# A change to a kernel

A Trainium2 kernel in raw Bass. Each change is traced through the code before it is run; then its result is given, and at the end why.

## The inputs

From the reference program:

~~~python
kernel_name = 'mk_xattn_ffn_d1_seqx_r2_6088c4'
~~~

The reference program's inputs, by name, type and shape:

~~~text
x: float32 [2, 2048, 512]
ctx_1024: float32 [2, 128, 512]
mask_Bx1xSxS2_fk0: float32 [2, 1, 2048, 128]
L0_xattn_wq_w: float32 [512, 512]
L0_xattn_wq_b: float32 [512]
L0_xattn_wk_w: float32 [512, 512]
L0_xattn_wk_b: float32 [512]
L0_xattn_wv_w: float32 [512, 512]
L0_xattn_wv_b: float32 [512]
L0_xattn_wo_w: float32 [512, 512]
L0_xattn_wo_b: float32 [512]
L0_ffn_w_freq_real: float32 [512, 512]
L0_ffn_w_freq_imag: float32 [512, 512]
L0_ffn_bias: float32 [512]
~~~

## The kernel

This version passes the check below. Parts that the changes do not touch are left out, as marked.

~~~python
from contextlib import ExitStack
import concourse.bass as bass
from concourse import mybir
ALU = mybir.AluOpType
ACT = mybir.ActivationFunctionType
AX = mybir.AxisListType
F32 = mybir.dt.float32
F32R = mybir.dt.float32r
F16 = mybir.dt.float16
D = 512
NB = 2
S = 2048
KEYS = 128
CH = 256
NC = NB * S // CH
NS = 4 * NC
V0, V1 = 2, NS + 16
NEG = 1e9
MASK_SCALE = 1e-9 / 32.0 ** 0.5 / 8.0
EPS = 1e-5
NX = 7
NM = 4
NT = 2
NZ = 3
NO = 8
SQ = 8.0
SO = 16.0
def plan():
    fills, slots, held = [], {}, []
    lead = [("W1", 0), ("CT", 0), ("CT", 1), ("K", 0), ("ST", 0), ("Q", 0, 0), ("Q", 0, 1), ("S", 0),
            ("W1", 1), ("Q", 0, 2), ("S", 1), ("K", 1), ("Q", 0, 3), ("ST", 1), ("Q", 1, 0), ("S", 2),
            ("Q", 1, 1), ("Q", 1, 2), ("Q", 1, 3)]
    front = []
    for f in lead:
        if f[0] == "S":
            front += [("S", f[1], 0), ("S", f[1], 1)]
        else:
            front.append(("G", len(fills)))
            fills.append(f)
    early = {
        2: [("V", 0), ("ST", 2)], 3: [("V", 1)],
        4: [("U", 0)], 5: [("U", 1)], 6: [("U", 2)], 7: [("U", 3)],
        8: [("M", 0)], 9: [("M", 1)], 10: [("M", 2)], 11: [("M", 3)],
    }
    queries = {2: [(2, 0), (2, 1)], 3: [(2, 2)], 4: [(2, 3), (3, 0)], 5: [(3, 1)], 6: [(3, 2), (3, 3)]}
    for v in range(V0, V1):
        c, r = divmod(v, 4)
        mid = {
            0: [("WO", c - 2, 0)],
            1: [("WO", c - 2, 1)],
            2: [("FF", c - 3, 0)],
            3: [("FF", c - 3, 1)],
        }[r]
        mid = [f for f in mid if 0 <= f[1] < NC] + early.get(v, [])
        late = [("Q",) + f for f in queries.get(v, [divmod(v + 9, 4)]) if f[0] < NC]
        base = len(fills)
        fills += mid + late
        mids = list(range(base, base + len(mid)))
        lates = list(range(base + len(mid), len(fills)))
        items = []
        if 0 <= v - 2 < NS:
            items += [("PT", v - 2, 0), ("PT", v - 2, 1)]
        items += [("G", n) for n in mids]
        if 0 <= v + 1 < NS:
            items += [("S", v + 1, 0), ("S", v + 1, 1)]
        if 0 <= v - 3 < NS:
            items += [("PV", v - 3)]
        items += [("G", n) for n in lates]
        slots[v] = (items, held, mids)
        held = lates
    return fills, front, slots
def stats_slot(c, t):
    return 3 + t if c == 4 else 4 * (c - 4) + 2 + t
def small_slot(c):
    return 2 if c == 3 else 4 * (c - 3)
def hi_slot(c):
    return 3 if c == 3 else 5 if c == 4 else 4 * (c - 3)
def lo_slot(c):
    return 3 if c == 3 else 4 * (c - 3) + 2
def bo_slot(c):
    return c + 5 if c < 5 else 4 * (c - 3) + 3
def build(nc, x, xt, ctx_in, mask, wq, bq, wk, bk, wv, bv, wo, bo, lparts, tables, bf, eye, sums, pick, out):
    fills, front, slots = plan()
    at = {f: n for n, f in enumerate(fills)}
    with ExitStack() as stack:
        def sem(name):
            return stack.enter_context(nc.semaphore(name))
        base = 16512
        top = nc.sbuf_usable_end
        stack.enter_context(nc.sbuf_tensor("arena", [128, (top - base) // 4 - 16], F32))
        pos = [base]
        def sb(name, shape, dt, where=None):
            n = 2 if dt == F16 else 4
            for s in shape[1:]:
                n *= s
            n = (n + 31) // 32 * 32
            a = pos[0] if where is None else where
            if where is None:
                pos[0] += n
            assert a + n <= top, (name, a + n, top)
            return nc.alloc_sbuf_tensor_at(name, shape, dt, offset=a), a
        xs, _ = sb("xs", [128, NX, 2, D], F32)
        xtr, _ = sb("xtr", [128, NT, 4, CH], F32)
# ... lines 104 to 117 left out
        ks, _ = sb("ks", [128, 4, 4, NB, KEYS], F16)
        vs, _ = sb("vs", [128, NB, D], F32)
        ident, _ = sb("ident", [128, 128], F32)
        ms, _ = sb("ms", [128, NM, 2, KEYS], F32)
        zs, _ = sb("zs", [128, NZ, 2, 4, KEYS], F32)
        pt, a_pt = sb("pt", [128, 2, 4, CH], F32)
        rec, a_rec = sb("rec", [128, 2, CH], F32)
        rzb, _ = sb("rzb", [128, 2, 8, 32], F32)
        cn, a_cn = sb("cn", [128, 2, CH], F32)
        ch, a_ch = sb("ch", [128, 2, 4, CH], F16)
        cl, a_cl = sb("cl", [128, 2, 4, CH], F16)
# ... lines 129 to 175 left out
        bank = [stack.enter_context(nc.psum_tensor(f"bank{i}", [128, 512], F32)) for i in range(8)]
        A, PB, CX, G = bank[0:2], bank[2:4], bank[4], bank[5:8]
# ... lines 178 to 189 left out
        g_done, sc_done, pt_done, pv_done = (sem(n) for n in ("g_done", "sc_done", "pt_done", "pv_done"))
        g_hi, ex_done, pt_copied, ch_done = (sem(n) for n in ("g_hi", "ex_done", "pt_copied", "ch_done"))
        w_hi, w_sc, rc_done = sem("w_hi"), sem("w_sc"), sem("rc_done")
        h1_done, h2_done, st_done, wz_hi = (sem(n) for n in ("h1_done", "h2_done", "st_done", "wz_hi"))
        g_free, tt_done, eq_done, mn_done = (sem(n) for n in ("g_free", "tt_done", "eq_done", "mn_done"))
        rz_done, cn_done, s1_done, a1_done, s2_done, a2_done, w_lo = (
            sem(n) for n in ("rz_done", "cn_done", "s1_done", "a1_done", "s2_done", "a2_done", "w_lo"))
        u_done, wz_lo, l0_done, m_hi, m_lo, b_zero, l2_done, l_hi, o_lo = (sem(n) for n in ("u_done", "wz_lo", "l0_done", "m_hi", "m_lo", "b_zero", "l2_done", "l_hi", "o_lo"))
        p_l1, p_l2, p_zero = (sem(n) for n in ("p_l1", "p_l2", "p_zero"))
        p_const, p_ms, p_nb, p_cl, p_st, p_xb, p_r2, p_x1b, p_sm, l_done, p_rz = (
            sem(n) for n in ("p_const", "p_ms", "p_nb", "p_cl", "p_st", "p_xb", "p_r2", "p_x1b", "p_sm", "l_done", "p_rz"))
# ... lines 201 to 204 left out
        def tile_of(c, t):
            return 2 * c + t
# ... lines 207 to 209 left out
        def w_view(w):
            return w.rearrange("(k p) n -> p k n", p=128)
        def stack_head(eng, c, j):
            for k, src in enumerate((qh, ql, qh)):
                eng.dma_start(qs[c % 2][32 * k:32 * k + 32, :, j, :],
                              src[32 * j:32 * j + 32, c % 2, :, :]).then_inc(d_q[c % 2], 16)
        def stack_k(eng, between):
            for k in range(3):
                if k == 2:
                    eng.wait_ge(g_free, at["K", 1] + 1)
                else:
                    eng.wait_ge(g_hi, hi_count[at["K", 1]])
                src = kl if k == 2 else kh
                for j in range(4):
                    eng.dma_start(ks[32 * k:32 * k + 32, :, j, :, :],
                                  src[32 * j:32 * j + 32, :, :, :]).then_inc(d_ks, 16)
                between[k]()
        def row(v):
            return v.rearrange("(o n) -> o n", o=1).broadcast_to([128, D])
        block = stack.enter_context(nc.Block())
        @block.sync
        def _(sp):
            def load_x(c):
                if c >= NX:
                    sp.wait_ge(g_free, at["WO", c - NX, 1] + 1)
                sp.dma_start(xs[:, c % NX], x_d[:, c]).then_inc(d_x[c % NX], 16)
            def load_xt(c):
                if c == NT:
                    sp.wait_ge(l0_done, 1)
                elif c > NT:
                    sp.wait_ge(p_l1, c - NT)
                sp.dma_start(xtr[:, c % NT], xt[:, c]).then_inc(d_xt[c % NT], 16)
            def load_mask(c):
                if c >= NM:
                    sp.wait_ge(tt_done, 2 * (4 * (c - NM) + 3) + 2)
                sp.dma_start(ms[:, c % NM], m_d[:, c]).then_inc(d_m[c % NM], 16)
            def stack_q(c):
                sp.wait_ge(g_free, at["Q", c, 3] + 1)
                if c >= 2:
                    sp.wait_ge(sc_done, 2 * (4 * (c - 2) + 3) + 2)
                for j in range(4):
                    stack_head(sp, c, j)
            def turn_x1n(c, t):
                n = tile_of(c, t)
                if c == NC - 1:
                    sp.wait_ge(g_done, at["Q", c, 3] + 1)
                    sp.wait_ge(h2_done, n + 1)
                    sp.dma_start_transpose(lasth[:, t], x1nh[:, t]).then_inc(d_t2[t], 16)
                    sp.wait_ge(l2_done, t + 1)
                    sp.dma_start_transpose(lastl[:, t], x1nl[:, t]).then_inc(d_t2[t], 16)
                    return
                sp.wait_ge(p_l2, n + 1)
                if c >= 1:
                    sp.wait_ge(g_done, at["FF", c - 1, t] + 1)
                for src, dst in ((x1nh, x1h), (x1nl, x1l)):
                    sp.dma_start_transpose(dst[:, t], src[:, t]).then_inc(d_t2[t], 16)
            def store(c, t):
                n = tile_of(c, t)
                sp.wait_ge(g_free, at["FF", c, t] + 1)
                sp.dma_start(o_d[:, n], x1[:, n % NO, :]).then_inc(d_o[n % NO], 16)
            def load_parts(i):
                sp.dma_start(lp[:, 4 * i:4 * i + 4, :], lparts[:, 4 * i:4 * i + 4, :]).then_inc(d_lp[i], 16)
            def load_half(dst, w, i, done):
                n = slice(256 * i, 256 * i + 256)
                sp.dma_start(dst[:, :, n], w_view(w)[:, :, n]).then_inc(done[i], 16)
            load_half(wqs, wq, 0, d_wq)
            load_x(0)
            load_xt(0)
            sp.dma_start(ident[:], eye).then_inc(d_eye, 16)
            sp.dma_start(cxs[:], ctx_in.rearrange("b k d -> k b d")).then_inc(d_cx, 16)
            load_half(wks, wk, 0, d_wk)
# ... lines 281 to 304 left out
            for v in range(V0, V1):
                c, r = divmod(v, 4)
                if v == 5:
                    stack_q(2)
                if r == 0 and 0 <= c - 3 < NC - 1:
                    turn_x1n(c - 3, 1)
                if r == 0 and 3 <= c + 2 < NC:
                    load_mask(c + 2)
                if r == 0 and 0 <= c - 4 < NC:
                    store(c - 4, 1)
                if r == 0 and 5 <= c + 4 < NC:
                    load_xt(c + 4)
                if r == 3 and 0 <= c - 2 < NC - 1:
                    turn_x1n(c - 2, 0)
                if r in (1, 2) and c - 2 == NC - 1:
                    turn_x1n(c - 2, r - 1)
                if r == 3 and 5 <= c + 5 < NC:
                    load_x(c + 5)
                if r == 3 and 0 <= c - 3 < NC:
                    store(c - 3, 0)
                if r == 3 and 3 <= c + 2 < NC:
                    stack_q(c + 2)
            for i in range(NO):
                sp.wait_ge(d_o[i], 16 * len(range(i, 2 * NC, NO)))
        @block.tensor
        def _(pe):
            def split_mm(o, pairs):
                mm = []
                for (h, l), (m, n) in pairs:
                    mm += [(h, m), (h, n), (l, m)]
                for i, (a, b) in enumerate(mm):
                    last = pe.matmul(o, a, b, start=(i == 0), stop=(i == len(mm) - 1))
                return last
            def full_mm(o, pairs, first=True):
                for i, (a, b) in enumerate(pairs):
                    last = pe.matmul(o, a, b, start=(first and i == 0), stop=(i == len(pairs) - 1))
                return last
            def stat_rows(o, c):
                pe.wait_ge(p_st, c + 1)
                for t in range(2):
                    last = pe.transpose(o[:, 256 + 128 * t:384 + 128 * t], stok[:, c % 2, t], ident[:])
                return last
            def fill(n):
                kind, c, *rest = fills[n]
                f = rest[0] if rest else 0
                o = G[n % 3]
                if n >= 3:
                    pe.wait_ge(g_free, n - 2)
                if kind == "CT":
                    if c == 0:
                        pe.wait_ge(d_eye, 16)
                        pe.wait_ge(d_cx, 16)
                    for k in range(4):
                        last = pe.transpose(o[:, 128 * k:128 * k + 128], cxs[:, c, 128 * k:128 * k + 128], ident[:])
                elif kind == "K":
                    pe.wait_ge(d_wk[c], 16)
                    pe.wait_ge(g_free, at["CT", 1] + 1)
                    for i in range(2):
                        g = 128 * (2 * c + i)
                        last = full_mm(o[:, 256 * i:256 * i + 256],
                                       [(wks[:, k, g:g + 128], cxt[:, k]) for k in range(4)])
                elif kind == "W1":
                    n1 = slice(256 * c, 256 * c + 256)
                    if c == 0:
                        pe.wait_ge(d_sel, 3 * 16)
                    pe.matmul(o[:, 0:256], selb[:], bqb[:, n1], start=True, stop=False)
                    pe.wait_ge(w_lo, c + 1)
                    last = full_mm(o[:, 0:256], [(selh[:], w[:, k, n1]) for w in (wqh, wql) for k in range(4)], False)
                elif kind == "ST":
                    last = stat_rows(o, c)
                elif kind == "V":
                    pe.wait_ge(d_wv, 16)
                    last = full_mm(o[:], [(cxt[:, k, c, :], wvs[:, k, :]) for k in range(4)])
                elif kind == "U":
                    pe.wait_ge(l_done if c < 2 else l_hi, 6)
                    pe.wait_ge(d_tb, 16)
                    u, dt = divmod(c, 2)
                    for k in range(2):
                        pairs = []
                        for part in range(2):
                            lhs = lp[:, 4 * (2 * u + part), 256 * k + 128 * dt:256 * k + 128 * dt + 128]
                            pairs.append((lhs, tb[:, 2 * part + k, :]))
                        last = full_mm(o[:, 256 * k:256 * k + 256], pairs)
                elif kind == "M":
                    pe.wait_ge(g_free, at["U", 3] + 1)
                    for k in range(2):
                        last = full_mm(o[:, 256 * k:256 * k + 256],
                                       [(us[:, p, 128 * c:128 * c + 128], tb[:, p, :]) for p in (k, 2 + k)])
                elif kind == "Q":
                    pe.wait_ge(w_lo, f // 2 + 1)
                    if c == 0:
                        pe.wait_ge(l0_done, 1)
                    else:
                        pe.wait_ge(p_l1, c)
                    g = slice(128 * f, 128 * f + 128)
                    mm = []
                    for k in range(4):
                        mm += [(wqh[:, k, g], xth[:, c % 2, k]), (wql[:, k, g], xth[:, c % 2, k]),
                               (wqh[:, k, g], xtl[:, c % 2, k])]
                    for i, (a, b) in enumerate(mm):
                        pe.matmul(o[:, 0:256], a, b, start=(i == 0), stop=False)
                    pe.wait_ge(wz_lo, f // 2 + 1)
                    pe.wait_ge(st_done, c + 1)
                    last = pe.matmul(o[:, 0:256], wz[:, g], srow[:, c % 2], start=False, stop=True)
                    if f == 2 and 3 <= c + 1 < NC:
                        last = stat_rows(o, c + 1)
                elif kind == "WO":
                    pe.wait_ge(o_lo, 2)
                    pe.wait_ge(ch_done, 4 * c + 4)
                    pe.wait_ge(p_cl, 4 * c + 4)
                    g = slice(128 * f, 128 * f + 128)
                    last = split_mm(o[:], [((ch[:, c % 2, k, g], cl[:, c % 2, k, g]), (woh[:, k, :], wol[:, k, :]))
                                           for k in range(4)])
                elif kind == "FF":
                    pe.wait_ge(m_lo, 4)
                    pe.wait_ge(d_t2[f], 32 * (c + 1))
                    h, l = (lasth, lastl) if c == NC - 1 else (x1h, x1l)
                    last = split_mm(o[:], [((h[:, f, k, :], l[:, f, k, :]), (mh[:, k, :], ml[:, k, :]))
                                           for k in range(4)])
                last.then_inc(g_done, 1)
            def scores(s, t):
                n = 2 * s + t
                c, g = divmod(s, 4)
                if n >= 2:
                    pe.wait_ge(tt_done, n - 1)
                if c == 0:
                    pe.wait_ge(kb_hi, 4 * (g // 2 + 1))
                    pe.wait_ge(kb_lo, 4 * (g // 2 + 1))
                    pe.wait_ge(g_free, at["Q", 0, g] + 1)
                    tok = slice(128 * t, 128 * t + 128)
                    for j in range(4):
                        last = full_mm(A[n % 2][:, 128 * j:128 * j + 128],
                                       [(qh[:, 0, g, tok], kbd[:, 0, g, j, :]), (ql[:, 0, g, tok], kbd[:, 0, g, j, :]),
                                        (qh[:, 0, g, tok], kbd[:, 1, g, j, :])])
                    last.then_inc(sc_done, 1)
                    return
                if s == 4:
                    pe.wait_ge(d_ks, 12 * 16)
                if g == 0:
                    pe.wait_ge(d_q[c % 2], 12 * 16 * ((c + 1) // 2))
                for j in range(4):
                    last = pe.matmul(A[n % 2][:, 128 * j:128 * j + 128], qs[c % 2][0:96, g, j, 128 * t:128 * t + 128],
                                     ks[0:96, g, j, c // (NC // NB), :], start=True, stop=True)
                last.then_inc(sc_done, 1)
            def turn(s, f):
                n = 2 * s + f
                pe.wait_ge(ex_done, s + 1)
                if n >= 2:
                    pe.wait_ge(pt_copied, n - 1)
                for i in range(2):
                    for t in range(2):
                        a = 256 * i + 128 * t
                        last = pe.transpose(PB[f][:, a:a + 128], zs[:, s % NZ, t, 2 * f + i, :], ident[:])
                last.then_inc(pt_done, 1)
            def weigh(s):
                c, g = divmod(s, 4)
                b = c // (NC // NB)
                pe.wait_ge(pt_copied, 2 * s + 2)
                if s >= 1:
                    pe.wait_ge(cn_done, s)
                else:
                    pe.wait_ge(g_free, at["V", 0] + 1)
                pe.wait_ge(p_rz, s + 1)
                for t in range(2):
                    pe.transpose(CX[:, 256 + 128 * t:384 + 128 * t],
                                 rzb[:, s % 2, 4 * t:4 * t + 4, :], ident[:])
                for j in range(4):
                    h = 32 * (4 * g + j)
                    last = pe.matmul(CX[32 * j:32 * j + 32, 0:256], vs[:, b, h:h + 32],
                                     pt[:, s % 2, j, :], start=True, stop=True)
                last.then_inc(pv_done, 1)
            def zeros(count):
                for i in range(count):
                    pe.matmul(CX[:, 0:256], qh[:, 1, 0, 0:128], qh[:, 1, 1, :], start=True, stop=True)
            pe.wait_ge(p_zero, 3)
            zeros(28)
            for item in front + [i for v in range(V0, V1) for i in slots[v][0]]:
                if item[0] == "S":
                    scores(*item[1:])
                elif item[0] == "G":
                    if fills[item[1]] == ("K", 0):
                        zeros(10)
                    fill(item[1])
                elif item[0] == "PT":
                    turn(*item[1:])
                else:
                    weigh(item[1])
        @block.scalar
        def _(act):
            def stat_copy(src, c):
                if c == 0:
                    act.wait_ge(p_zero, 3)
                return act.copy(srow[0:64, c % 2], src[0:64, 256:512])
            def hi(n):
                kind, c, *rest = fills[n]
                if kind == "ST":
                    act.wait_ge(g_done, n + 1)
                    stat_copy(G[n % 3], c).then_inc(st_done, 1)
                if n not in hi_count:
                    return
                f = rest[0] if rest else 0
                src = G[n % 3]
                act.wait_ge(g_done, n + 1)
                if kind in ("U", "M"):
                    if c >= 2 or kind == "M":
                        act.wait_ge(g_free, (at[kind, c - 2] if c >= 2 else at["U", c + 2]) + 1)
                    last = act.copy(od[:, c % 2], src[:, 256:512])
                elif kind == "K":
                    if c == 0:
                        act.wait_ge(d_b, 16)
                    for i in range(2):
                        g = 2 * c + i
                        last = act.activation(kh[:, g].rearrange("p b k -> p (b k)"), src[:, 256 * i:256 * i + 256],
                                              ACT.Identity, bias=bkc[:, g:g + 1])
                elif kind == "W1":
                    last = act.copy(wz[:, 256 * c:256 * c + 256], src[:, 0:256])
                elif kind == "Q":
                    if f == 2 and 3 <= c + 1 < NC:
                        stat_copy(src, c + 1).then_inc(st_done, 1)
                    if f == 0 and c == 2:
                        act.wait_ge(sc_done, 8)
                    if f == 0 and c >= 3:
                        act.wait_ge(d_q[c % 2], 12 * 16 * ((c - 1) // 2))
                    last = act.copy(qh[:, c % 2, f, :], src[:, 0:256])
                last.then_inc(g_hi, 1)
            def high_m(c):
                act.wait_ge(g_free, at["M", c] + 1)
                act.activation(mh[:, c, :], mf[:], ACT.Identity, scale=SO / D).then_inc(m_hi, 1)
            def split_hi(c):
                act.wait_ge(d_xt[c % NT], 16 * (c // NT + 1))
                if c >= 2:
                    act.wait_ge(g_done, at["Q", c - 2, 3] + 1)
                act.copy(xth[:, c % 2], xtr[:, c % NT]).then_inc(h1_done, 1)
            def norm_hi2(c, t):
                n = tile_of(c, t)
                act.wait_ge(g_free, at["WO", c, t] + 1)
                if c >= 1:
                    act.wait_ge(d_t2[t], 32 * c)
                act.copy(x1nh[:, t], x1[:, n % NO, :]).then_inc(h2_done, 1)
            def exps(s, t):
                if t == 0:
                    act.wait_ge(p_nb, s + 1)
                for j in range(4):
                    z = zs[:, s % NZ, t, j, :]
                    i = 4 * t + j
                    last = act.activation(z, z, ACT.Exp, bias=nbias[:, s % 4, i:i + 1], scale=-NEG,
                                          accum_out=zsum[:, s % 4, i:i + 1])
                if t == 1:
                    last.then_inc(ex_done, 1)
            def copy_pt(s, f):
                act.wait_ge(pt_done, 2 * s + f + 1)
                if f == 0 and s >= 2:
                    act.wait_ge(pv_done, s - 1)
                act.copy(pt[:, s % 2, 2 * f:2 * f + 2, :], PB[f][:]).then_inc(pt_copied, 1)
            def copy_rec(s):
                act.wait_ge(pv_done, s + 1)
                act.copy(rec[:, s % 2, :], CX[:, 256:512]).then_inc(rc_done, 1)
            def ctx_hi(s):
                c, g = divmod(s, 4)
                act.wait_ge(cn_done, s + 1)
                if g == 0 and c >= 2:
                    act.wait_ge(g_done, at["WO", c - 2, 1] + 1)
                act.copy(ch[:, c % 2, g, :], cn[:, s % 2, :]).then_inc(ch_done, 1)
            act.dma_start(bkc[:], bk).then_inc(d_b, 16)
            act.dma_start(selh[:], sums).then_inc(d_sel, 16)
            act.dma_start(selb[:], pick).then_inc(d_sel, 16)
            act.wait_ge(b_zero, 1)
            act.dma_start(bqb[0:1, :], bq.rearrange("(o n) -> o n", o=1)).then_inc(d_sel, 16)
            def high_q(i):
                n = slice(256 * i, 256 * i + 256)
                act.wait_ge(d_wq[i], 16)
                act.activation(wqh[:, :, n], wqs[:, :, n], ACT.Identity, scale=SQ).then_inc(w_hi, 1)
# ... lines 577 to 579 left out
            hi(at["K", 0])
            hi(at["ST", 0])
            high_q(1)
            hi(at["Q", 0, 0])
# ... lines 584 to 590 left out
            hi(at["Q", 0, 3])
            hi(at["ST", 1])
            split_hi(2)
            hi(at["Q", 1, 0])
# ... lines 595 to 599 left out
            for v in range(V0, V1):
                c, r = divmod(v, 4)
                held, mids = slots[v][1:]
                if 0 <= v - 4 < NS:
                    copy_rec(v - 4)
                if 2 <= v - 1 < NS:
                    exps(v - 1, 0)
                if 0 <= v - 2 < NS:
                    copy_pt(v - 2, 0)
                    copy_pt(v - 2, 1)
                if v == 2:
                    act.wait_ge(d_wo, 16)
                    act.activation(wos[:], wos[:], ACT.Identity, scale=SO).then_inc(w_sc, 1)
                    act.wait_ge(w_sc, 1)
                    act.copy(woh[:], wos[:]).then_inc(w_hi, 1)
                if 2 <= v - 1 < NS:
                    exps(v - 1, 1)
                if 0 <= v - 4 < NS:
                    ctx_hi(v - 4)
                if 0 <= v - 9 < 4:
                    high_m(v - 9)
                for n in held + mids:
                    hi(n)
                if r == 1 and 0 <= c - 2 < NC:
                    norm_hi2(c - 2, 0)
                if r == 2 and 0 <= c - 2 < NC:
                    norm_hi2(c - 2, 1)
                for a in range(3, NC):
# ... lines 628 to 630 left out
        def _(dve):
            def lo(n):
                kind, c, *rest = fills[n]
                f = rest[0] if rest else 0
                src = G[n % 3]
                if n in hi_count:
                    dve.wait_ge(g_hi, hi_count[n])
                elif kind == "ST":
                    dve.wait_ge(st_done, c + 1)
                else:
                    dve.wait_ge(g_done, n + 1)
                if kind == "CT":
                    last = dve.tensor_copy(cxt[:, :, c], src[:].rearrange("p (k n) -> p k n", k=4))
                elif kind == "V":
                    dve.wait_ge(d_bv, 16)
                    last = dve.tensor_tensor(vs[:, c, :], src[:], bvb[:], ALU.add)
                elif kind == "U":
                    dve.wait_ge(o_lo, 2)
                    dve.bn_stats(stu[:], src[:, 0:256]).then_inc(u_done, 1)
                    dve.wait_ge(u_done, 2 * c + 1)
                    dve.bn_aggr(agu[:], stu[:]).then_inc(u_done, 1)
                    dve.wait_ge(u_done, 2 * c + 2)
                    for i, o in enumerate((ALU.add, ALU.subtract)):
                        last = dve.scalar_tensor_tensor(out=us[:, c, 256 * i:256 * i + 256], in0=src[:, 0:256],
                                                        scalar=agu[:, 0:1], in1=od[:, c % 2], op0=ALU.subtract, op1=o)
                elif kind == "M":
                    if c >= 1:
                        dve.wait_ge(m_lo, c)
                    for i, o in enumerate((ALU.add, ALU.subtract)):
                        last = dve.tensor_tensor(mf[:, 256 * i:256 * i + 256], src[:, 0:256], od[:, c % 2], o)
                elif kind == "K":
                    for i in range(2):
                        g = 2 * c + i
                        last = dve.scalar_tensor_tensor(
                            out=kl[:, g].rearrange("p b k -> p (b k)"), in0=src[:, 256 * i:256 * i + 256],
                            scalar=bkc[:, g:g + 1], in1=kh[:, g].rearrange("p b k -> p (b k)"),
                            op0=ALU.add, op1=ALU.subtract)
                elif kind == "W1":
                    z = wz[32:64, 256 * c:256 * c + 256]
                    dve.tensor_tensor(z, src[32:64, 0:256], z, ALU.subtract).then_inc(wz_lo, 1)
                    dve.wait_ge(wz_lo, c + 1)
                    dve.engine_nop().then_inc(g_free, 1)
                    return
                elif kind == "ST":
                    dve.engine_nop().then_inc(g_free, 1)
                    return
                elif kind == "Q":
                    last = dve.tensor_tensor(ql[:, c % 2, f, :], src[:, 0:256], qh[:, c % 2, f, :], ALU.subtract)
                elif kind == "WO":
                    n1 = tile_of(c, f)
                    dve.wait_ge(p_xb, n1 + 1)
                    if n1 >= NO:
                        dve.wait_ge(d_o[n1 % NO], 16 * (n1 // NO))
                    last = dve.scalar_tensor_tensor(out=x1[:, n1 % NO, :], in0=src[:], scalar=1.0 / SO,
                                                    in1=xs[:, c % NX, f, :], op0=ALU.mult, op1=ALU.add)
                elif kind == "FF":
                    n1 = tile_of(c, f)
                    dve.wait_ge(p_x1b, n1 + 1)
                    last = dve.scalar_tensor_tensor(out=x1[:, n1 % NO, :], in0=src[:], scalar=rs2[:, n1 % NO:n1 % NO + 1],
                                                    in1=x1[:, n1 % NO, :], op0=ALU.mult, op1=ALU.add)
                last.then_inc(g_free, 1)
            def low_m(c):
                dve.wait_ge(m_hi, c + 1)
                dve.scalar_tensor_tensor(out=ml[:, c, :], in0=mf[:], scalar=SO / D, in1=mh[:, c, :],
                                         op0=ALU.mult, op1=ALU.subtract).then_inc(m_lo, 1)
            def mask_mul(s, t):
                n = 2 * s + t
                c = s // 4
                dve.wait_ge(sc_done, n + 1)
                dve.wait_ge(p_ms, c + 1)
                if t == 0 and s >= NZ:
                    dve.wait_ge(pt_done, 2 * (s - NZ) + 2)
                dve.tensor_tensor(zs[:, s % NZ, t], A[n % 2][:].rearrange("p (h k) -> p h k", h=4),
                                  ms[:, c % NM, t, :].unsqueeze(1).broadcast_to([128, 4, KEYS]),
                                  ALU.mult).then_inc(tt_done, 1)
            def zero_to_neg(s):
                z = zs[:, s % NZ].rearrange("p t h k -> p (t h k)")
                dve.wait_ge(tt_done, 2 * s + 2)
                dve.scalar_tensor_tensor(out=z, in0=z, scalar=0.0, in1=z, op0=ALU.is_equal,
                                         op1=ALU.subtract).then_inc(eq_done, 1)
            def least(s):
                dve.wait_ge(eq_done, s + 1)
                dve.tensor_reduce(nmin[:, s % 4, :], zs[:, s % NZ].rearrange("p t h k -> p (t h) k"),
                                  AX.X, ALU.min).then_inc(mn_done, 1)
            def recip(s):
                dve.wait_ge(ex_done, s + 1)
                dve.reciprocal(rz[:, s % 4, :], zsum[:, s % 4, :]).then_inc(rz_done, 1)
            def ctx_norm(s):
                dve.wait_ge(rc_done, s + 1)
                if s >= 2:
                    dve.wait_ge(p_cl, s - 1)
                dve.tensor_tensor(cn[:, s % 2, :], CX[:, 0:256], rec[:, s % 2, :], ALU.mult).then_inc(cn_done, 1)
            def split_lo0():
                dve.wait_ge(h1_done, 1)
                dve.tensor_tensor(xtl[:, 0], xtr[:, 0], xth[:, 0], ALU.subtract).then_inc(l0_done, 1)
            def stats1(c, t):
                n = tile_of(c, t)
                if t == 0:
                    dve.wait_ge(d_x[c % NX], 16 * (c // NX + 1))
                    if c >= 2:
                        dve.wait_ge(p_st, c - 1)
                if n >= 2:
                    dve.wait_ge(a1_done, n - 1)
                dve.bn_stats(st1[:, t, :], xs[:, c % NX, t, :]).then_inc(s1_done, 1)
            def mean1(c, t):
                n = tile_of(c, t)
                dve.wait_ge(s1_done, n + 1)
                dve.bn_aggr(ag1[:, c % 2, t, :], st1[:, t, :]).then_inc(a1_done, 1)
            def fold(n):
                q, i = divmod(n, 3)
                o1, o2 = ((ALU.add, ALU.add), (ALU.subtract, ALU.add),
                          (ALU.add, ALU.subtract), (ALU.subtract, ALU.subtract))[q]
                a, b, o = ((0, 1, o1), (2, 3, o1), (0, 2, o2))[i]
                if i == 0:
                    dve.wait_ge(d_lp[q], 16)
                if i == 2:
                    dve.wait_ge(l_hi, n - 6)
                a, b = 4 * q + a, 4 * q + b
                dve.tensor_tensor(lp[:, a, :], lp[:, a, :], lp[:, b, :], o).then_inc(l_hi, 1)
            def last_lo2(t):
                n = tile_of(NC - 1, t)
                dve.wait_ge(h2_done, n + 1)
                dve.tensor_tensor(x1nl[:, t], x1[:, n % NO, :], x1nh[:, t], ALU.subtract).then_inc(l2_done, 1)
            def moments(c):
                for stats in (stats1, mean1):
                    for t in range(2):
                        stats(c, t)
            def spread_k(h):
                dve.wait_ge(p_kz, 1)
                dve.wait_ge(g_free, at["K", h] + 1)
                for j in range(4):
                    q = slice(32 * j, 32 * j + 32)
                    dve.tensor_copy(kbd[q, 1, 2 * h:2 * h + 2, j, :], kl[q, 2 * h:2 * h + 2, 0, :]).then_inc(kb_lo, 1)
            def stats2(c, t):
                n = tile_of(c, t)
                dve.wait_ge(g_free, at["WO", c, t] + 1)
                if n >= 2:
                    dve.wait_ge(p_r2, n - 1)
                dve.bn_stats(st2[:, t, :], x1[:, n % NO, :]).then_inc(s2_done, 1)
            def mean2(c, t):
                n = tile_of(c, t)
                dve.wait_ge(s2_done, n + 1)
                dve.bn_aggr(ag2[:, t, :], st2[:, t, :]).then_inc(a2_done, 1)
            def low_q(i):
                n = slice(256 * i, 256 * i + 256)
                dve.wait_ge(w_hi, i + 1)
                dve.scalar_tensor_tensor(out=wql[:, :, n], in0=wqs[:, :, n], scalar=SQ, in1=wqh[:, :, n],
                                         op0=ALU.mult, op1=ALU.subtract).then_inc(w_lo, 1)
            dve.memset(bqb[:], 0.0).then_inc(b_zero, 1)
            low_q(0)
# ... lines 781 to 787 left out
            spread_k(0)
            lo(at["ST", 0])
            lo(at["Q", 0, 0])
            lo(at["Q", 0, 1])
# ... lines 792 to 805 left out
            lo(at["Q", 0, 3])
            lo(at["ST", 1])
            moments(3)
            lo(at["Q", 1, 0])
# ... lines 810 to 812 left out
            for v in range(V0, V1):
# ... lines 814 to 818 left out
                if 0 <= v < NS:
                    zero_to_neg(v)
                if 0 <= v - 4 < NS:
                    ctx_norm(v - 4)
                if 0 <= v < NS:
                    least(v)
                if 0 <= v - 9 < 4:
                    low_m(v - 9)
                for n in held + mids:
                    lo(n)
                tasks = []
                tasks += [(stats1, mean1, a, t) for a in range(4, NC) for t in range(2) if stats_slot(a, t) == v]
                if r == 0 and 0 <= c - 2 < NC:
                    tasks.append((stats2, mean2, c - 2, 0))
                if r == 1 and 0 <= c - 2 < NC:
                    tasks.append((stats2, mean2, c - 2, 1))
                for stats, _, *ct in tasks:
                    stats(*ct)
                if 0 <= v - 2 < NS:
                    recip(v - 2)
                for _, mean, *ct in tasks:
                    mean(*ct)
                if c - 2 == NC - 1 and r < 2:
                    last_lo2(r)
                if v in (3, 4):
# ... lines 844 to 846 left out
        def _(pool):
            small = [0]
            def step(ins):
                small[0] += 1
                ins.then_inc(p_sm, 1)
                pool.wait_ge(p_sm, small[0])
            def stat_cols(c):
# ... lines 854 to 861 left out
                if c >= 2:
                    pool.wait_ge(st_done, c - 1)
                z = stok[:, c % 2, :, 0:64].rearrange("p t (u w) -> p t u w", u=2)[:, :, :, 0:2]
                step(pool.tensor_copy(z, h16[:].unsqueeze(2).broadcast_to([128, 2, 2, 2])))
                pool.tensor_tensor(stok[:, c % 2, :, 2:4], a, h16[:], ALU.subtract).then_inc(p_st, 1)
            def split_lo(c):
                pool.wait_ge(h1_done, c + 1)
                pool.tensor_tensor(xtl[:, c % 2], xtr[:, c % NT], xth[:, c % 2], ALU.subtract).then_inc(p_l1, 1)
            def add_bo(c, t):
                if c == 0 and t == 0:
                    pool.wait_ge(d_bb, 2 * 16)
                pool.wait_ge(a1_done, 2 * c + t + 1)
                z = xs[:, c % NX, t, :]
                pool.tensor_tensor(z, z, bob[:], ALU.add).then_inc(p_xb, 1)
            def rstd2(c, t):
                n = tile_of(c, t)
                pool.wait_ge(a2_done, n + 1)
                step(pool.tensor_scalar(ve2[:, t:t + 1], ag2[:, t, 1:2], EPS, SO * SO, ALU.add, ALU.mult))
                if n >= NO:
                    pool.wait_ge(g_free, at["FF", (n - NO) // 2, t] + 1)
                pool.tensor_tensor(rs2[:, n % NO:n % NO + 1], ve2[:, t:t + 1], half[:, 0, 0:1], ALU.pow).then_inc(p_r2, 1)
            def norm_lo2(c, t):
                n = tile_of(c, t)
                pool.wait_ge(h2_done, n + 1)
                pool.tensor_tensor(x1nl[:, t], x1[:, n % NO, :], x1nh[:, t], ALU.subtract).then_inc(p_l2, 1)
            def add_bf(c, t):
                n = tile_of(c, t)
                pool.wait_ge(s2_done, n + 1)
                if c == NC - 1:
                    pool.wait_ge(l2_done, t + 1)
                else:
                    pool.wait_ge(p_l2, n + 1)
                pool.wait_ge(p_r2, n + 1)
                z = x1[:, n % NO, :]
                pool.tensor_tensor(z, z, bfb[:], ALU.add).then_inc(p_x1b, 1)
            def scale_mask(c):
                pool.wait_ge(d_m[c % NM], 16 * (c // NM + 1))
                pool.wait_ge(p_st, c + 1)
                for t in range(2):
                    z = ms[:, c % NM, t]
                    last = pool.tensor_scalar(z, z, rs1[:, c % 4, t:t + 1], MASK_SCALE, ALU.mult, ALU.mult)
                last.then_inc(p_ms, 1)
            def bias(s):
                pool.wait_ge(mn_done, s + 1)
                if s >= 4:
                    pool.wait_ge(ex_done, s - 3)
                pool.tensor_scalar(nbias[:, s % 4, :], nmin[:, s % 4, :], NEG, None, ALU.mult).then_inc(p_nb, 1)
            def spread(s):
                pool.wait_ge(rz_done, s + 1)
                if s >= 2:
                    pool.wait_ge(pv_done, s - 1)
                pool.tensor_copy(rzb[:, s % 2], rz[:, s % 4, :].unsqueeze(2).broadcast_to([128, 8, 32])).then_inc(p_rz, 1)
            def ctx_lo(s):
                c, g = divmod(s, 4)
                pool.wait_ge(ch_done, s + 1)
                pool.tensor_tensor(cl[:, c % 2, g, :], cn[:, s % 2, :], ch[:, c % 2, g, :],
                                   ALU.subtract).then_inc(p_cl, 1)
            def fold(n):
                q, i = divmod(n, 3)
                o1, o2 = ((ALU.add, ALU.add), (ALU.subtract, ALU.add),
                          (ALU.add, ALU.subtract), (ALU.subtract, ALU.subtract))[q]
                a, b, o = ((0, 1, o1), (2, 3, o1), (0, 2, o2))[i]
                if i == 0:
                    pool.wait_ge(d_lp[q], 16)
                if i == 2:
                    pool.wait_ge(l_done, n)
                a, b = 4 * q + a, 4 * q + b
                pool.tensor_tensor(lp[:, a, :], lp[:, a, :], lp[:, b, :], o).then_inc(l_done, 1)
            def last_lo2(t):
                n = tile_of(NC - 1, t)
                pool.wait_ge(h2_done, n + 1)
                pool.tensor_tensor(x1nl[:, t], x1[:, n % NO, :], x1nh[:, t], ALU.subtract).then_inc(l2_done, 1)
            def low_o():
                pool.wait_ge(w_hi, 3)
                for i in range(2):
                    k = slice(2 * i, 2 * i + 2)
                    pool.tensor_tensor(wol[:, k], wos[:, k], woh[:, k], ALU.subtract).then_inc(o_lo, 1)
            def spread_k(h):
                pool.wait_ge(g_hi, hi_count[at["K", h]])
                for j in range(4):
                    q = slice(32 * j, 32 * j + 32)
                    pool.tensor_copy(kbd[q, 0, 2 * h:2 * h + 2, j, :],
                                     kh[q, 2 * h:2 * h + 2, 0, :]).then_inc(kb_hi, 1)
                    pool.wait_ge(kb_hi, 4 * h + j + 1)
# ... lines 946 to 973 left out
            for v in range(V0, V1):
                c, r = divmod(v, 4)
                if 0 <= v - 3 < NS:
                    spread(v - 3)
                for a in range(5, NC):
                    if small_slot(a) == v:
                        stat_cols(a)
                if r == 1 and 0 <= c - 3 < NC:
                    add_bf(c - 3, 0)
                    add_bf(c - 3, 1)
                if r == 1 and 0 <= c - 2 < NC:
                    rstd2(c - 2, 0)
                if r == 2 and 0 <= c - 2 < NC:
                    rstd2(c - 2, 1)
                if r == 2 and 0 <= c - 2 < NC - 1:
                    norm_lo2(c - 2, 0)
                if r == 3 and 0 <= c - 2 < NC - 1:
                    norm_lo2(c - 2, 1)
                if 0 <= v < NS:
                    bias(v)
                if 0 <= v - 4 < NS:
                    ctx_lo(v - 4)
                for a in (3, 4):
                    if small_slot(a) == v:
                        stat_cols(a)
                for a in range(NC):
                    if bo_slot(a) == v:
                        add_bo(a, 0)
                        add_bo(a, 1)
                if r == 0 and 2 <= c + 1 < NC:
                    scale_mask(c + 1)
                for a in range(3, NC):
# ... lines 1006 to 1009 left out
def frequencies():
    import numpy as np
    return np.concatenate([np.arange(0, D // 2, 2), np.arange(1, D // 2, 2)])
# ... lines 1013 to 1018 left out
    def four(m):
        return [m[np.ix_(p, p)].copy(), m[np.ix_(q, p)].copy(), m[np.ix_(p, q)].copy(), m[np.ix_(q, q)].copy()]
# ... lines 1021 to 1034 left out
def select_rows():
    import numpy as np
    sums, pick = np.zeros((128, 128), np.float16), np.zeros((128, 128), np.float32)
    sums[:, [0, 2, 32]] = -1.0
    pick[0, [1, 3, 33]] = SQ
    return sums, pick
def dft_tables():
    import numpy as np
    n = D // 2
    kj = np.outer(frequencies(), np.arange(n)) % D
    c, s = np.cos(2 * np.pi * kj / D), np.sin(2 * np.pi * kj / D)
    c[0] = 0.5
    s[0] = 1.0 - 2.0 * (np.arange(n) % 2)
    t = np.concatenate([c, s]).astype(np.float32).reshape(4, 128, n).transpose(1, 0, 2)
    return np.ascontiguousarray(t)
def kernel(x, ctx_1024, mask_Bx1xSxS2_fk0, L0_xattn_wq_w, L0_xattn_wq_b, L0_xattn_wk_w, L0_xattn_wk_b,
# ... lines 1051 to 1066 left out
    args = [nc.dram_tensor(n, a.shape, mybir.dt.from_np(a.dtype), kind="ExternalInput").ap()
            for n, a in arrays.items()]
    args.append(nc.dram_tensor("out_0", (NB, S, D), F32, kind="ExternalOutput").ap())
# ... lines 1070 to 1073 left out
~~~

## The check

Each version is built for the chip and then run in the instruction-level simulator with its race detector on. The run must end, and the outputs must be finite and agree with the reference within bounds. A version can fail by a data race, a semaphore race, a deadlock, NaN or inf, wrong values, a read of memory that it has not written, or a refusal by the build. The simulator fills memory that was never written with NaN and refuses most reads of bytes that still belong to an earlier tile. The race detector takes semaphore waits and drains, with what follows from them, as order. Queue order serves between TensorE's matmuls and transposes, except in the row-tile case below; on another engine it does not order a compute instruction's write after an earlier compute instruction's read, whatever the distance. It also counts as data races, when nothing orders them, two engines on one PSUM bank and 32-partition quadrant, reads included; two matmuls from different row tiles of one tiling mode into one bank and quadrant; and two Pool instructions in which different Q7 cores both read or both write the same 16 partitions, the cores being counted from each operand's start partition. A wait on an engine's compute instruction covers its earlier compute instructions. Most reads of SBUF or PSUM bytes last written under another tensor's name are refused, padding included.

## Change 1, to the kernel above

~~~diff
--- before.py
+++ after.py
@@ -26,7 +26,7 @@
 SQ = 8.0
 SO = 16.0
 def plan():
-    fills, slots, held = [], {}, []
+    fills, slots, held, turned = [], {}, [], {}
     lead = [("W1", 0), ("CT", 0), ("CT", 1), ("K", 0), ("ST", 0), ("Q", 0, 0), ("Q", 0, 1), ("S", 0),
             ("W1", 1), ("Q", 0, 2), ("S", 1), ("K", 1), ("Q", 0, 3), ("ST", 1), ("Q", 1, 0), ("S", 2),
             ("Q", 1, 1), ("Q", 1, 2), ("Q", 1, 3)]
@@ -52,23 +52,32 @@
             3: [("FF", c - 3, 1)],
         }[r]
         mid = [f for f in mid if 0 <= f[1] < NC] + early.get(v, [])
-        late = [("Q",) + f for f in queries.get(v, [divmod(v + 9, 4)]) if f[0] < NC]
+        late = []
+        for f in queries.get(v, [divmod(v + 9, 4)]):
+            if f[1] == 2 and 3 <= f[0] + 1 < NC:
+                late.append(("ST", f[0] + 1))
+            if f[0] < NC:
+                late.append(("Q",) + f)
+        if 0 <= v - 3 < NS and not late:
+            late.append(("R", v - 3))
         base = len(fills)
         fills += mid + late
         mids = list(range(base, base + len(mid)))
         lates = list(range(base + len(mid), len(fills)))
+        if 0 <= v - 3 < NS:
+            turned[v - 3] = len(fills) - 1
         items = []
+        if v % 2 == 0 and 0 <= v - 4 < NS:
+            items += [("PV", v - 4), ("PV", v - 3)]
         if 0 <= v - 2 < NS:
             items += [("PT", v - 2, 0), ("PT", v - 2, 1)]
         items += [("G", n) for n in mids]
         if 0 <= v + 1 < NS:
             items += [("S", v + 1, 0), ("S", v + 1, 1)]
-        if 0 <= v - 3 < NS:
-            items += [("PV", v - 3)]
         items += [("G", n) for n in lates]
         slots[v] = (items, held, mids)
         held = lates
-    return fills, front, slots
+    return fills, front, slots, turned
 def stats_slot(c, t):
     return 3 + t if c == 4 else 4 * (c - 4) + 2 + t
 def small_slot(c):
@@ -80,7 +89,7 @@
 def bo_slot(c):
     return c + 5 if c < 5 else 4 * (c - 3) + 3
 def build(nc, x, xt, ctx_in, mask, wq, bq, wk, bk, wv, bv, wo, bo, lparts, tables, bf, eye, sums, pick, out):
-    fills, front, slots = plan()
+    fills, front, slots, turned = plan()
     at = {f: n for n, f in enumerate(fills)}
     with ExitStack() as stack:
         def sem(name):
@@ -344,6 +353,12 @@
                 for t in range(2):
                     last = pe.transpose(o[:, 256 + 128 * t:384 + 128 * t], stok[:, c % 2, t], ident[:])
                 return last
+            step_of = {n: s for s, n in turned.items()}
+            def turn_rz(o, s):
+                pe.wait_ge(p_rz, s + 1)
+                for t in range(2):
+                    last = pe.transpose(o[:, 256 + 128 * t:384 + 128 * t], rzb[:, s % 2, 4 * t:4 * t + 4, :], ident[:])
+                return last
             def fill(n):
                 kind, c, *rest = fills[n]
                 f = rest[0] if rest else 0
@@ -406,8 +421,6 @@
                     pe.wait_ge(wz_lo, f // 2 + 1)
                     pe.wait_ge(st_done, c + 1)
                     last = pe.matmul(o[:, 0:256], wz[:, g], srow[:, c % 2], start=False, stop=True)
-                    if f == 2 and 3 <= c + 1 < NC:
-                        last = stat_rows(o, c + 1)
                 elif kind == "WO":
                     pe.wait_ge(o_lo, 2)
                     pe.wait_ge(ch_done, 4 * c + 4)
@@ -421,6 +434,8 @@
                     h, l = (lasth, lastl) if c == NC - 1 else (x1h, x1l)
                     last = split_mm(o[:], [((h[:, f, k, :], l[:, f, k, :]), (mh[:, k, :], ml[:, k, :]))
                                            for k in range(4)])
+                if n in step_of:
+                    last = turn_rz(o, step_of[n])
                 last.then_inc(g_done, 1)
             def scores(s, t):
                 n = 2 * s + t
@@ -460,17 +475,14 @@
                 c, g = divmod(s, 4)
                 b = c // (NC // NB)
                 pe.wait_ge(pt_copied, 2 * s + 2)
-                if s >= 1:
-                    pe.wait_ge(cn_done, s)
+                if s >= 2:
+                    pe.wait_ge(cn_done, s - s % 2)
                 else:
                     pe.wait_ge(g_free, at["V", 0] + 1)
-                pe.wait_ge(p_rz, s + 1)
-                for t in range(2):
-                    pe.transpose(CX[:, 256 + 128 * t:384 + 128 * t],
-                                 rzb[:, s % 2, 4 * t:4 * t + 4, :], ident[:])
+                o = slice(256 * (s % 2), 256 * (s % 2) + 256)
                 for j in range(4):
                     h = 32 * (4 * g + j)
-                    last = pe.matmul(CX[32 * j:32 * j + 32, 0:256], vs[:, b, h:h + 32],
+                    last = pe.matmul(CX[32 * j:32 * j + 32, o], vs[:, b, h:h + 32],
                                      pt[:, s % 2, j, :], start=True, stop=True)
                 last.then_inc(pv_done, 1)
             def zeros(count):
@@ -519,8 +531,6 @@
                 elif kind == "W1":
                     last = act.copy(wz[:, 256 * c:256 * c + 256], src[:, 0:256])
                 elif kind == "Q":
-                    if f == 2 and 3 <= c + 1 < NC:
-                        stat_copy(src, c + 1).then_inc(st_done, 1)
                     if f == 0 and c == 2:
                         act.wait_ge(sc_done, 8)
                     if f == 0 and c >= 3:
@@ -557,8 +567,10 @@
                     act.wait_ge(pv_done, s - 1)
                 act.copy(pt[:, s % 2, 2 * f:2 * f + 2, :], PB[f][:]).then_inc(pt_copied, 1)
             def copy_rec(s):
-                act.wait_ge(pv_done, s + 1)
-                act.copy(rec[:, s % 2, :], CX[:, 256:512]).then_inc(rc_done, 1)
+                act.wait_ge(g_done, turned[s] + 1)
+                if s >= 2:
+                    act.wait_ge(cn_done, s - 1)
+                act.copy(rec[:, s % 2, :], G[turned[s] % 3][:, 256:512]).then_inc(rc_done, 1)
             def ctx_hi(s):
                 c, g = divmod(s, 4)
                 act.wait_ge(cn_done, s + 1)
@@ -671,7 +683,7 @@
                     dve.wait_ge(wz_lo, c + 1)
                     dve.engine_nop().then_inc(g_free, 1)
                     return
-                elif kind == "ST":
+                elif kind in ("ST", "R"):
                     dve.engine_nop().then_inc(g_free, 1)
                     return
                 elif kind == "Q":
@@ -717,9 +729,10 @@
                 dve.reciprocal(rz[:, s % 4, :], zsum[:, s % 4, :]).then_inc(rz_done, 1)
             def ctx_norm(s):
                 dve.wait_ge(rc_done, s + 1)
+                dve.wait_ge(pv_done, s - s % 2 + 2)
                 if s >= 2:
                     dve.wait_ge(p_cl, s - 1)
-                dve.tensor_tensor(cn[:, s % 2, :], CX[:, 0:256], rec[:, s % 2, :], ALU.mult).then_inc(cn_done, 1)
+                dve.tensor_tensor(cn[:, s % 2, :], CX[:, 256 * (s % 2):256 * (s % 2) + 256], rec[:, s % 2, :], ALU.mult).then_inc(cn_done, 1)
             def split_lo0():
                 dve.wait_ge(h1_done, 1)
                 dve.tensor_tensor(xtl[:, 0], xtr[:, 0], xth[:, 0], ALU.subtract).then_inc(l0_done, 1)
@@ -909,7 +922,7 @@
             def spread(s):
                 pool.wait_ge(rz_done, s + 1)
                 if s >= 2:
-                    pool.wait_ge(pv_done, s - 1)
+                    pool.wait_ge(g_done, turned[s - 2] + 1)
                 pool.tensor_copy(rzb[:, s % 2], rz[:, s % 4, :].unsqueeze(2).broadcast_to([128, 8, 32])).then_inc(p_rz, 1)
             def ctx_lo(s):
                 c, g = divmod(s, 4)
~~~

### Trace

1. The hunks, in order.
   - `plan`: `turned` is added. `ST` fills for c+1 = 3..15 become separate late fills before `Q(c,2)`. `("R", s)` fills appear where a slot has no late fill. `turned[v-3]` is the last fill of slot v. `PV` moves to the start of even slots, in pairs. The return value and its unpacking grow by one.
   - PE: `turn_rz` transposes `rzb[:, s % 2]` into columns 256:512 of `G[n % 3]`. `Q` loses its `stat_rows`. `weigh` uses CX half `s % 2`, with new `cn_done` counts and no `p_rz` wait.
   - ACT: `Q` loses its `stat_copy`. `copy_rec` reads G and waits on `g_done` and `cn_done`.
   - DVE: `R` is released by a nop. `ctx_norm` waits on `pv_done` and reads a CX half.
   - Pool: `spread` waits on `g_done` instead of `pv_done`.

2. Fill numbering. NC = 16, NS = 64, and slots run 2..79. The lead holds 16 fills (0..15). Slot 2 has V0=16, ST2=17, Q20=18, Q21=19. Slot 3 has V1=20, ST3=21, Q22=22, so `turned[0] = 22`. Slot 4 has U0=23, Q23=24, Q30=25, so `turned[1] = 25`. Slot 6 has late fills ST4, Q32, Q33. Slot 54 gives Q(15,3). Slots 55..66 have no Q, and each gets `R` with s = 52..63. Could `turned` name a WO, FF or U fill, whose columns 256:512 are live? Every slot 3..66 has a late fill that ends in Q or R, because ST is appended before its Q. Q uses only `o[:, 0:256]`, so this closes.

3. Separate ST fills. `p_st` c+1 for ST3 comes from `stat_cols(3)` at Pool slot 2, and ST3 is in slot 3. For ST4 it is Pool slot 4 against PE slot 6. For c = 8, Q(8,2) is in slot 25 and `small_slot(9)` = 24. `hi` has an ST branch that copies to `srow` and increments `st_done`; `lo` waits `st_done, c + 1`. The ACT order is ST0, ST1, ST2 (slot 2), ST3 (held in slot 4), so the counts keep their meaning. Is `srow[c % 2]` still being read by Q(c-2,3)? ACT waits for the ST fill's `g_done`, and PE issued Q(c-2,3) earlier; matmuls complete in order. Closed. Q30 needs `st_done` 4, given by ACT in slot 4 while PE is still before Q30's last matmul. ACT reaches it after `copy_rec(0)`, `exps(3)`, `copy_pt(2)` and `ctx_hi(0)`, which need PE only up to PT(2) of slot 4.

4. The G bank with two contents. PE writes Q, then transposes, and only then executes `last.then_inc(g_done, 1)`. A transpose that starts a new group clears bits over the bank, not data (the Trainium skill, PSUM page), and the Q group is already finished. Can fill n+3 overwrite the reciprocals before ACT copies them? For Q, ACT slot s+4 runs `copy_rec(s)` before `hi(held)`. DVE's `lo` waits for `g_hi` and then gives `g_free`, and the wait covers the earlier ACT copy. That also keeps DVE's read of columns 0:256 off the bank during ACT's read.

5. For R there is no `hi` work if `hi_count` lacks it; the lines that build `hi_count` are left out. `lo(R)` waits only `g_done, n + 1` before the nop. Is ACT's read ordered? In DVE slot s+4, `ctx_norm(s)` comes before `for n in held + mids`, and it waits `rc_done, s + 1`. The nop follows that wait, so `g_free` follows the copy. For s = 63 the fill is in slot 66 and both consumers are in slot 67. Closed.

6. CX. Slot 4 runs `weigh(0)` into 0:256 and `weigh(1)` into 256:512. Slot 6 runs 2 and 3, and slot 66 runs 62 and 63; all 64 are issued. `weigh(2)` and `weigh(3)` wait `cn_done` 2, which is both earlier reads. `ctx_norm(0)` and `ctx_norm(1)` wait `pv_done` 2; `ctx_norm(2)` and `ctx_norm(3)` wait 4. Does DVE ever read one half while PE writes the other? For the pair 2k, 2k+1, DVE waits for 2k+2 and the next write waits for `cn_done` 2k+2, so no. ACT no longer reads CX. `start=True` in the second half clears bits only, and no later matmul accumulates there. The four outputs are different column tiles, which may share a bank. `zeros` wrote the bank earlier in PE order. Each half is 1 KiB, inside the 2 KiB bank.

7. SBUF double buffers.
   - `rzb[s % 2]`: `spread(s)` waits `g_done, turned[s - 2] + 1`, the transpose that read it. For s = 2 the value is 23.
   - `rec[s % 2]`: `copy_rec(s)` waits `cn_done, s - 1`, so `ctx_norm(s-2)` has read it.
   - `pt[s % 2]`: `copy_pt(s)` waits `pv_done, s - 1`, so `weigh(s-2)` has read it.
   - `cn`: `p_cl, s - 1` stays.
   - `rz[s % 4]`: is `recip(s)` still behind `spread(s-4)`? In slot s+2 DVE first runs `ctx_norm(s-2)`, whose `rc_done` follows the fill that waited `p_rz, s - 1`. Pool had by then done `spread(s-2)`. Closed.
   - `zsum`: `exps(s)` waits `p_nb`, and Pool's `bias(s)` follows `spread(s-3)` and its `rz_done`. Closed.

8. First writes over possible aliases (addresses `a_rec`, `a_cn`, `a_ch`; the placements are left out). `copy_rec(0)` formerly waited for `weigh(0)`, which waited for V0's release and `p_rz`. It now waits for fill 22, which required `g_free` 20, V0 (16) included, and `p_rz` 1. That covers everything the old wait covered. `cn` and `ch` follow it.

9. Deadlock, first trips. PE slot 3: fill 22 needs `g_free` 20, from DVE's held work in slot 3, and `p_rz` 1, from Pool slot 3 after `recip(0)` in DVE slot 2. PE slot 4: `weigh(1)` needs `pt_copied` 4, from ACT slot 3; `copy_pt(1)` has no `pv_done` wait. `copy_pt(2)` in ACT slot 4 needs `pv_done` 1 and `pt_done` 5, both early in PE slot 4. `ctx_norm(0)` in DVE slot 4 needs `pv_done` 2, also there. Fill 24 needs fill 21 (ST3) released: DVE slot 4 waits `st_done` 4 from ACT slot 4, as in step 3.

10. A crowded slot is 6: Q33 waits for the release of U2, three fills earlier. DVE slot 6 frees U2 after `ctx_norm(2)`, which needs `pv_done` 4 at the start of PE slot 6, and after held Q31, already issued. No cycle. Slot 9 has mids WO(0,1), M1 and late ST5, Q42: Q42 waits for WO(0,1), released in DVE slot 9. For a general even v, `weigh(v-3)` needs `pt_copied` from ACT slot v-1 and `cn_done` v-4 from DVE slot v-1. For odd v, `copy_pt(v-2)` needs `weigh(v-4)`, done in slot v-1. In slots 55..66 each R waits on fills whose release lies in the same or an earlier slot.

11. Operands. `turn_rz` transposes a float32 [128, 128] view into PSUM, the same form as the removed lines. `R` sets `last` in `turn_rz`, so `last.then_inc` is defined, and `f` falls to 0 in both `fill` and `lo`. PE's removed `p_rz` wait is needed only by the transpose, which carries it. PE's weaker `cn_done` wait guarded only CX.

12. Weighing. No fault remains on the printed lines. The riskiest new access is ACT's read of `G[turned[s] % 3][:, 256:512]` in an R fill, whose bank DVE frees with a bare nop; `dve.wait_ge(rc_done, s + 1)` in the preceding `ctx_norm` closes it. Residual doubt rests on the unseen `hi_count` lines. The forecast is that the version passes.

Verdict before the run: it passes the check (chance of passing: 88 in 100).

### Result

The version passed the check. It also gave the right result on a Trainium2 chip.

## Why change 1 passed

A near version failed with a data race:

~~~text
PsumBankConflict: PSUM bank conflict (core 0): DVE READ(bank4) and the earlier PE WRITE(bank4) both use PSUM bank 4, partitions 0-31, and nothing orders them: the earlier instruction is PE instruction #366 and engine DVE is only synchronized with PE instructions through #365.
Prior Instruction I-1142 :  PE Matmult wait:S[g_free]>=17 out=[dt.float32@bank4_set+256:[[512, 32], [1, 256]]] in=[dt.float32@pt_69_set+1024:[[2048, 128], [1, 256]], dt.float32@vs_65_set+128:[[1024, 128], [1, 32]]] start_tensor_calc=True stop_tensor_calc=True tile_size=(128, 32) tile_position=(0, 0) 
[cut]
~~~

From that version to this one:

~~~diff
--- before.py
+++ after.py
@@ -477,5 +477,5 @@
                 pe.wait_ge(pt_copied, 2 * s + 2)
                 if s >= 2:
-                    pe.wait_ge(cn_done, s - 1)
+                    pe.wait_ge(cn_done, s - s % 2)
                 else:
                     pe.wait_ge(g_free, at["V", 0] + 1)
@@ -730,5 +730,5 @@
             def ctx_norm(s):
                 dve.wait_ge(rc_done, s + 1)
-                dve.wait_ge(pv_done, s + 1)
+                dve.wait_ge(pv_done, s - s % 2 + 2)
                 if s >= 2:
                     dve.wait_ge(p_cl, s - 1)
~~~

The tightest place is PSUM bank 4. `weigh` now writes CX in halves of 256 columns, while `ctx_norm` reads one half. Disjoint columns do not help: the stated check and the Trainium skill's PSUM page both forbid two engines on one bank and 32-partition quadrant.

Two waits therefore work by pairs. `dve.wait_ge(pv_done, s - s % 2 + 2)` makes `ctx_norm(0)` wait for 2, so `weigh(1)` has finished. `pe.wait_ge(cn_done, s - s % 2)` makes `weigh(2)` wait for 2, so both reads of the earlier pair are over.

The near version had `dve.wait_ge(pv_done, s + 1)`, so `ctx_norm(0)` passed at 1. Its message fits I-1142 being the first matmul of `weigh(1)`: output `bank4_set+256`, `pt` offset 1024 (s % 2 = 1), `vs` offset 128 (g = 1), and `g_free` 17, which is `at["V", 0] + 1`. The message does not name the DVE reader; it is likely `ctx_norm(0)`, synchronized only through PE #365, one instruction before #366.

The near PE wait, `cn_done, s - 1`, counts only `ctx_norm(0)` before `weigh(2)`. There another wait happens to cover `ctx_norm(1)`: fill 27 waits for `g_free` 25, and DVE releases fill 24 in slot 5 only after `ctx_norm(1)`. That cover is not general: before `weigh(8)` the printed lines order only `ctx_norm(6)`, so `ctx_norm(7)` may still read. The near PE wait is not in the message and is not run separately.

The reciprocals moved to G are kept by `rc_done` before DVE's `g_free`.

The trace in hindsight. Step 6 decided it, with counts that hold: `pv_done` 2 and 4 for the first two pairs, `cn_done` 2 before `weigh(2)` and `weigh(3)`. Step 8 is false in "That covers everything the old wait covered": `pv_done` 1 covered `weigh(0)`, which now runs in slot 4, after fill 22 of slot 3. No harm follows on the printed lines, since `ctx_norm(0)` itself waits for `pv_done` 2. Step 5 left `hi_count` open for R, and step 4 assumed Q is in it; those lines are left out. Step 8 also lacked the placements. The pass settles these doubts for the simulator, and the chip gave the right result.

To carry over. When two buffers are packed into column halves of one PSUM bank, on the same quadrants, and both halves are written before either is read, as here, check that each reader on another engine waits for the last write to either half, and that the next write waits for the last read of both, counting the semaphores per pair.
